# A change to a kernel

A Trainium2 kernel in raw Bass. Each change is traced through the code before it is run; then its result is given, and at the end why.

## The inputs

From the reference program:

~~~python
kernel_name = 'mk_adaln_d1_jaxref_r4_8f7cc7'
_drawn_inputs = setup_inputs
def setup_inputs(seed: int=0):
    np.random.seed(seed)
    _w = jnp.asarray
    def _L0_attn_setup():
        import jax, jax.numpy as jnp
        import numpy as np
        import math
        DIM = 256
        H = 16
        DK = DIM // H
        SEG = 128
        NN = 2
        DIL = 4
        B, L = (2, 2048)
        def _attn(q, k, v):
            scores = jnp.einsum('bshqd,bshkd->bshqk', q, k) / math.sqrt(q.shape[-1])
            a = jax.nn.softmax(scores, axis=-1)
            return jnp.einsum('bshqk,bshkd->bshqd', a, v)
        key = jax.random.key(seed)
        ks = jax.random.split(key, 9)
        scale = 1.0 / math.sqrt(DIM)
        def lin(k):
            return jax.random.normal(k, (DIM, DIM), jnp.float32) * scale
        return {'x': jax.random.normal(ks[0], (B, L, DIM), jnp.float32), 'Wq': lin(ks[1]), 'bq': jnp.zeros((DIM,), jnp.float32), 'Wk': lin(ks[2]), 'bk': jnp.zeros((DIM,), jnp.float32), 'Wv': lin(ks[3]), 'bv': jnp.zeros((DIM,), jnp.float32), 'Wo': lin(ks[4]), 'bo': jnp.zeros((DIM,), jnp.float32)}
    _L0_attn_in = _L0_attn_setup()
    def _L0_ffn_setup():
        import jax, jax.numpy as jnp
        import numpy as np
        B, N, D, E, R, K = (4, 512, 256, 8, 64, 2)
        key = jax.random.key(seed)
        ks = jax.random.split(key, 5)
        scale = 0.02
        return {'x': jax.random.normal(ks[0], (B, N, D), dtype=jnp.float32), 'gate_w': jax.random.normal(ks[1], (D, E), dtype=jnp.float32) * scale, 'Wu': jax.random.normal(ks[2], (E, D, R), dtype=jnp.float32) * scale, 'Wv': jax.random.normal(ks[3], (E, D, R), dtype=jnp.float32) * scale, 'Wo': jax.random.normal(ks[4], (E, R, D), dtype=jnp.float32) * scale}
    _L0_ffn_in = _L0_ffn_setup()
    _L0_c = _w((lambda *s: np.random.randn(*s).astype(np.float32) * 0.05)(8, 256))
    _L0_wmod = _w((lambda *s: np.random.randn(*s).astype(np.float32) * 0.05)(256, 6 * 256) * 256 ** (-0.5))
    _d = {'L0_attn_x': _L0_attn_in['x'], 'L0_attn_Wq': _L0_attn_in['Wq'], 'L0_attn_bq': _L0_attn_in['bq'], 'L0_attn_Wk': _L0_attn_in['Wk'], 'L0_attn_bk': _L0_attn_in['bk'], 'L0_attn_Wv': _L0_attn_in['Wv'], 'L0_attn_bv': _L0_attn_in['bv'], 'L0_attn_Wo': _L0_attn_in['Wo'], 'L0_attn_bo': _L0_attn_in['bo'], 'L0_ffn_gate_w': _L0_ffn_in['gate_w'], 'L0_ffn_Wu': _L0_ffn_in['Wu'], 'L0_ffn_Wv': _L0_ffn_in['Wv'], 'L0_ffn_Wo': _L0_ffn_in['Wo'], 'L0_c': _L0_c, 'L0_wmod': _L0_wmod}
    _x0 = _d['L0_attn_x']
    _d['L0_attn_x'] = jax.random.normal(jax.random.fold_in(jax.random.key(seed), 1), (8, 2048, 256), dtype=_x0.dtype)
    del _x0
    return _d
def setup_inputs(seed=0):
    import zlib
    import numpy as np
    out = dict(_drawn_inputs(seed))
    spreads = {'L0_attn_bq': (0.0, 0.8),
     'L0_attn_bk': (0.0, 0.8),
     'L0_attn_bv': (0.0, 0.1),
     'L0_attn_bo': (0.0, 0.332)}
    factors = {'L0_ffn_gate_w': 8.0, 'L0_ffn_Wu': 8.0, 'L0_ffn_Wv': 8.0, 'L0_ffn_Wo': 8.0}
    for name, (base, spread) in spreads.items():
        noise = np.random.default_rng([zlib.crc32(name.encode()), seed]).standard_normal(out[name].shape)
        drawn = base * np.exp(spread * noise) if base else spread * noise
        out[name] = jnp.asarray(drawn.astype(out[name].dtype))
    for name, factor in factors.items():
        out[name] = (out[name] * factor).astype(out[name].dtype)
    return out
~~~

## The kernel

This version passes the check below. Parts that the changes do not touch are left out, as marked.

~~~python
from contextlib import ExitStack
import concourse.bass as bass
from concourse import mybir
ALU = mybir.AluOpType
ACT = mybir.ActivationFunctionType
AX_X = mybir.AxisListType.X
F32 = mybir.dt.float32
F32R = mybir.dt.float32r
BF16 = mybir.dt.bfloat16
U32 = mybir.dt.uint32
P = 128
DIM = 256
CH = DIM // P
HEADS = 16
DK = DIM // HEADS
HP = HEADS // CH
DIL = 4
ND = P // DIL
NG = 5
NEXP, RANK = 8, 64
ER = NEXP * RANK
EPS = 1e-5
PLACES = 2 * 8 + 2
OWN = NG - 1
STACK = 6 * DK
ROWS = STACK + 2 * NG
Q_PARTS = [0, 0, 1, 0, 2, 1]
K_PARTS = [0, 1, 0, 2, 0, 1]
VW = DK + 1
HC = 32
OW = 4 * VW + HC
RING = 4
PROBS = 4
MOD_LOADS = 3
QKV_LOADS = 8
CONST_LOADS = 24
SILU_READY = 3
QKV_READY = 8
MODS_READY = 10
WEIGHTS_READY = 14
SETUP_V = 31
SETUP_A = 6
ONEHOT_READY = 6
KD_CLEAR = 10
BLOCKS_CLEAR = 11
SETUP_P = 13
def view(ap, dims):
    return bass.AP(ap.tensor, ap.offset, [ap.ap[0]] + [list(d) for d in dims])
def wait(eng, sem, value):
    if not (isinstance(value, int) and value <= 0):
        eng.wait_ge(sem, value)
def wait_apart(eng, sem, value, passed):
    if not (isinstance(value, int) and value <= 0):
        eng.wait_ge(sem, value)
        eng.sem_inc(passed, 1)
def adaln_block(nc, x, wq, bq, wk, bk, wv, bv, wo, bo, gate_w, w_up, w_gate, w_down, c, wmod, out):
    batches, length, _ = x.shape
    segs = length // P
    pairs = batches * segs // 2
    seq_pairs = segs // 2
    seq_shift = seq_pairs.bit_length() - 1
    assert seq_pairs == 1 << seq_shift and pairs % RING == 0 and 2 * RING == 8
    x_pairs = x.rearrange("b (s i p) d -> (b s) p i d", i=2, p=P)
    out_pairs = out.rearrange("b (s i p) d -> (b s) p i d", i=2, p=P)
    ctx = ExitStack()
    with ctx:
        def sb(name, shape, dt=F32):
            return ctx.enter_context(nc.sbuf_tensor(name, shape, dt))
        def sem(name):
            return ctx.enter_context(nc.semaphore(name))
        vseg_words = ND * HEADS * VW
        v_scr = nc.dram_tensor("v_scr", [batches * (segs + 4), ND, HEADS * VW], F32, kind="Internal").ap()
        g_scr = nc.dram_tensor("g_scr", [batches, 3 * DIM], F32, kind="Internal").ap()
# ... lines 74 to 84 left out
        sT_c = sb("sT_c", [P, CH, batches])
        QS = sb("QS", [P, RING, HP, CH, 2 * P], BF16)
        KS = sb("KS", [P, RING, HP, CH, 2 * P], BF16)
        KD = sb("KD", [P, HP * CH, PLACES, ND], BF16)
# ... lines 89 to 144 left out
        ps_m = [ctx.enter_context(nc.psum_tensor(f"ps_m{n}", [P, 512], F32)) for n in range(2)]
        ps_s = [ctx.enter_context(nc.psum_tensor(f"ps_s{n}", [P, 512], F32)) for n in range(2)]
        ps_o = [ctx.enter_context(nc.psum_tensor(f"ps_o{n}", [P, 512], F32)) for n in range(2)]
        ps_d = [ctx.enter_context(nc.psum_tensor(f"ps_d{n}", [P, 512], F32)) for n in range(2)]
# ... lines 149 to 155 left out
        setup_v = sem("setup_v")
        setup_p = sem("setup_p")
# ... lines 158 to 183 left out
        rs1_done = sem("rs1_done")
        h_full = sem("h_full")
        h_evac = sem("h_evac")
        h_split = sem("h_split")
        qk_evac = sem("qk_evac")
        qk_high = sem("qk_high")
        qk_split = sem("qk_split")
        v_evac = sem("v_evac")
        kd_done = sem("kd_done")
# ... lines 193 to 231 left out
        def on(pair):
            return not isinstance(pair, int) or 0 <= pair < pairs
        def done(pair):
            return min(max(pair + 1, 0), pairs) if isinstance(pair, int) else pair + 1
        def rows_of(t, pair):
            if isinstance(pair, int):
                return t[pair]
            return t[bass.ds(pair, 1)].rearrange("a p i d -> (a p) i d")
        def run_steps(eng, step):
            for p in range(-4, pairs + 2):
                step(p, p % RING)
        def seq_of(pair):
            return pair >> seq_shift
        def v_slot(pair):
            return (pair + 2 * seq_of(pair)) * 2 + 2
        @block.sync
        def _(sp):
            loads = 0
            def const_load(dst, src, loaded=const_in):
                sp.dma_start(dst, src).then_inc(loaded, 16)
                return 1
            def staged(at, n):
                return stage[:, at:at + n]
            wmod_by_rows = wmod.rearrange("(k p) n -> p k n", p=P)
# ... lines 256 to 280 left out
            for j in range(HP):
                for k in range(CH):
                    row = (2 * j + k) % HP * DK
                    loads += const_load(stage_o[row:row + DK, (j // 4) * DIM:(j // 4 + 1) * DIM],
                                        wo[(k * HP + j) * DK:(k * HP + j + 1) * DK, :])
            loads += const_load(bo8[:, :], bass.AP(bo.tensor, 0, [[0, batches], [1, DIM]]))
            loads += const_load(gatew[:, :, :], gate_w.rearrange("(k p) e -> p k e", p=P))
            assert loads == CONST_LOADS
            sp.wait_ge(setup_p, BLOCKS_CLEAR)
            for e in (0, segs + 2):
                sp.dma_start(bass.AP(v_scr.tensor, e * vseg_words,
                                     [[HEADS * VW, 2 * ND], [(segs + 4) * vseg_words, batches], [1, HEADS * VW]]),
                             view(v_blk[0:2 * ND, 0, 0, 0, 0:1], [(0, batches), (1, HEADS * VW)])
                             ).then_inc(pads_out, 16)
            def maxima(pair, u, i):
                wait_apart(sp, mT_evac, 2 * pair + i + 1, settled)
                wait_apart(sp, m_in[i], 32 * pair, settled)
                for a in range(2):
                    row = STACK + a * NG
                    sp.dma_start(QS[row:row + NG, u, :, :, i * P:(i + 1) * P].rearrange("g j k q -> g (j k) q"),
                                 mT[0:NG * HEADS, a, :]).then_inc(m_in[i], 16)
            def stacks(pair, u, n):
                if pair == 1 and n == 0:
                    sp.wait_ge(setup_v, WEIGHTS_READY)
                if pair == 2 and n == 0:
                    sp.wait_ge(setup_v, SETUP_V)
                wait_apart(sp, qk_split, 2 * pair + n + 1, settled)
                wait_apart(sp, ss_done, 16 * (pair - RING + 1), settled)
                wait_apart(sp, stack_in[n], 96 * pair, settled)
                dst = (QS, KS)[n]
                for blk, part in enumerate((Q_PARTS, K_PARTS)[n]):
                    sp.dma_start(dst[blk * DK:(blk + 1) * DK, u, :, :, :].rearrange("c j k t -> c j (k t)"),
                                 parts[:, n, part, :]).then_inc(stack_in[n], 16)
            def load_x(p, u):
                wait_apart(sp, x_loaded, 16 * p, settled)
                wait_apart(sp, xT_done, p - 1, settled)
                sp.dma_start(x_in[:, u % 2, :, :], rows_of(x_pairs, p)).then_inc(x_loaded, 16)
            def step(p, u):
                if RING <= p < pairs - RING:
                    load_x(p + 4, u)
                if p == 1:
                    sp.wait_ge(gates_out, 16)
                if p == -1:
                    sp.wait_ge(pads_out, 32)
                if on(p - 1):
                    wait_apart(sp, res_loaded, 32 * (p - 1), settled)
                    wait_apart(sp, stored, 16 * (p - 2), settled)
                    sp.dma_start(x_res[:, (u + 1) % 2, :, :], rows_of(x_pairs, p - 1)).then_inc(res_loaded, 16)
                    sp.dma_start(gates[:, (u + 1) % 2, :],
                                 bass.AP(g_scr.tensor, seq_of(p - 1) * (3 * DIM), [[0, P], [1, 3 * DIM]])
                                 ).then_inc(res_loaded, 16)
                if on(p):
                    wait_apart(sp, v_out, 16 * done(p + 1), settled)
                    wait_apart(sp, vblk_done, 2 * p, settled)
                    load_near_v(1, v_slot(p) + 1)
                if on(p + 1):
                    wait_apart(sp, v_out, 16 * done(p + 2), settled)
                    wait_apart(sp, vblk_done, 2 * p + 1, settled)
                    load_near_v(0, v_slot(p + 1))
                if on(p):
                    maxima(p, u, 1)
                a = (u + 3) % RING
                if on(p + 3):
                    for n in range(2):
                        stacks(p + 3, a, n)
                        if n == 0 and isinstance(p, int) and p < RING - 1 and on(p + 5):
                            load_x(p + 5, u + 1)
                if on(p + 1):
                    maxima(p + 1, (u + 1) % RING, 0)
                if on(p - 2):
                    wait_apart(sp, res_done, p - 1, settled)
                    sp.dma_start(rows_of(out_pairs, p - 2), x_res[:, u % 2, :, :]).then_inc(stored, 16)
                if on(p + 3):
                    wait_apart(sp, v_out, 16 * (p + 3), settled)
                    wait_apart(sp, v_evac, p + 4, settled)
                    at = v_slot(p + 3)
                    sp.dma_start(
                        bass.AP(v_scr.tensor, at * vseg_words, [[HEADS * VW, ND], [vseg_words, 2], [1, HEADS * VW]]),
                        v_own[0:P:DIL, a, :, :, :].rearrange("p i h w -> p i (h w)")).then_inc(v_out, 16)
                if p == -1:
                    sp.dma_start(g_scr, gates8[:, :]).then_inc(gates_out, 16)
            def neighbours(slot):
                return bass.AP(v_scr.tensor, (slot - 2) * vseg_words,
                               [[3 * vseg_words, 2], [HEADS * VW, ND], [1, HEADS * VW]])
            def load_near_v(i, slot):
                for half in range(2):
                    sp.dma_start(v_dil[half * 2 * ND:(half + 1) * 2 * ND, i, :],
                                 neighbours(slot + half)).then_inc(vdil_in[i], 16)
            run_steps(sp, step)
            sp.wait_ge(stored, 16 * pairs)
            sp.wait_ge(v_out, 16 * pairs)
            for n in range(2):
                sp.wait_ge(m_in[n], 32 * pairs)
                sp.wait_ge(stack_in[n], 96 * pairs)
        @block.tensor
        def _(pe):
            def split_mm(dst, stat, mov, first, last):
                (s_hi, s_lo), (m_hi, m_lo) = stat, mov
                nc.tensor.matmul(dst, s_hi, m_hi, start=first, stop=False)
                nc.tensor.matmul(dst, s_hi, m_lo, start=False, stop=False)
                return nc.tensor.matmul(dst, s_lo, m_hi, start=False, stop=last)
            def w(at, n):
                return w_hi[:, at:at + n], w_lo[:, at:at + n]
            mods = stage[:, 5120:8192].rearrange("p (k n) -> p k n", k=CH)
            def modulations(first):
                for n, m in ((0, 1), (1, 0)) if first else ((2, 4), (3, 3)):
                    for k in range(CH):
                        at = (n * CH + k) * batches
                        for kk in range(CH):
                            col = m * DIM + k * P
                            mm = nc.tensor.matmul(ps_m[0][:, at:at + batches], mods[:, kk, col:col + P],
                                                  sT_c[:, kk, :], start=(kk == 0), stop=(kk == CH - 1))
                mm.then_inc(setup_t, 1)
            def gate_rows():
                for n, m in enumerate((2, 5)):
                    for kk in range(CH):
                        mm = nc.tensor.matmul(ps_m[1][0:batches, n * DIM:(n + 1) * DIM], sT_c[:, kk, :],
                                              mods[:, kk, m * DIM:(m + 1) * DIM],
                                              start=(kk == 0), stop=(kk == CH - 1))
                mm.then_inc(setup_t, 1)
            pe.wait_ge(setup_a, 2)
            pe.wait_ge(mods_in, 16 * MOD_LOADS)
            modulations(True)
            pe.wait_ge(setup_p, KD_CLEAR)
            def bank_left(p, last, *before):
                wait(pe, *last)
                if not 2 * RING <= p < pairs - 2 * RING:
                    for use in before:
                        wait(pe, *use)
            def x_transposed(p, u):
                pe.wait_ge(ln1_done, p + 1)
                bank_left(p, (s2_done, 2 * done(p - 5)), (qk_evac, 2 * done(p - 1)))
                for k in range(CH):
                    for i in range(2):
                        mm = nc.tensor.transpose(ps_d[0][:, (2 * k + i) * P:(2 * k + i + 1) * P],
                                                 x_in[:, u % 2, i, k * P:(k + 1) * P], ident[:, :])
                mm.then_inc(xT_done, 1)
# ... lines 418 to 437 left out
            def experts_transposed(p, i):
                pe.wait_ge(s3_done, 2 * p + i + 1)
                if i == 0:
                    pe.wait_ge(s1_done, 2 * p + 2)
                else:
                    pe.wait_ge(sT_split, 2 * p + 1)
                for e in range(4):
                    mm = nc.tensor.transpose(ps_d[1][:, e * P:(e + 1) * P], s_act[:, i, e * P:(e + 1) * P],
                                             ident[:, :])
                mm.then_inc(sT_done, 1)
            def project(p, n):
                pe.wait_ge(h_split, p + 1)
                if p == 0 and n == 0:
                    pe.wait_ge(setup_v, QKV_READY)
                if n == 1:
                    bank_left(p, (mT_evac, 2 * done(p - 3)), (qk_evac, 2 * p + 1))
# ... lines 454 to 485 left out
            def g_transposed(p):
                pe.wait_ge(ln2_done, p + 1)
                pe.wait_ge(mT_evac, min(2 * p + 5, 2 * pairs) if isinstance(p, int) else 2 * p + 5)
                for k in range(CH):
                    for i in range(2):
# ... lines 491 to 493 left out
            def gate_logits(p):
                pe.wait_ge(g_evac, p + 1)
                for i in range(2):
                    for kk in range(CH):
                        mm = nc.tensor.matmul(lgts[:, i * NEXP:(i + 1) * NEXP], g32[:, kk, i * P:(i + 1) * P],
                                              gatew[:, kk, :], start=(kk == 0), stop=(kk == CH - 1))
                mm.then_inc(lg_done, 1)
            def experts_up(p, i, n):
# ... lines 502 to 504 left out
                elif n == 0:
                    bank_left(p, (y_done, done(p - 1)), (oT_split, p + 1))
                else:
                    pe.wait_ge(lg_read, p + 1)
                for kk in range(CH):
                    mm = split_mm(ps_d[1 - n][:, :],
                                  (g_hi[:, kk, i * P:(i + 1) * P], g_lo[:, kk, i * P:(i + 1) * P]),
                                  w(2048 + 1024 * n + 512 * kk, ER), kk == 0, kk == CH - 1)
                mm.then_inc(uv_done, 1)
            def near_keys(rows, j, k, r):
                return KD[0:rows, 2 * j + k, 2 * r:2 * r + 4, :].rearrange("p s n -> p (s n)")
            def scores_for_max(p, u, t):
                i, j = divmod(t, HP)
                if t == 0 and p == 0:
                    pe.wait_ge(setup_v, SETUP_V)
                if t == 0:
                    pe.wait_ge(stack_in[0], 96 * (p + 1))
                    pe.wait_ge(stack_in[1], 96 * (p + 1))
                    pe.wait_ge(kd_done, min(2 * p + 3, 2 * pairs) if isinstance(p, int) else 2 * p + 3)
                if t == HP:
                    pe.wait_ge(kd_done, 2 * done(p + 1))
                wait(pe, max_done, 16 * p + t - 1)
                bank = ps_m[t % 2]
                own = slice(i * P, (i + 1) * P)
                for k in range(CH):
                    q = QS[0:STACK, u, j, k, own]
                    nc.tensor.matmul(bank[:, 2 * k * P:(2 * k + 1) * P], q, KS[0:STACK, u, j, k, own],
                                     start=True, stop=True)
                    mm = nc.tensor.matmul(bank[:, (2 * k + 1) * P:(2 * k + 2) * P], q,
                                          near_keys(STACK, j, k, 2 * u + i), start=True, stop=True)
                mm.then_inc(sm_done, 1)
            def scores_for_exp(p, u, t):
                i, j = divmod(t, HP)
                if t == 0 and p == 0:
                    pe.wait_ge(setup_a, SETUP_A)
                    pe.wait_ge(const_in, 16 * CONST_LOADS)
                if j == 0:
                    pe.wait_ge(m_in[i], 32 * (p + 1))
                wait(pe, exp_done, 16 * p + t - 1)
                bank = ps_s[t % 2]
                own = slice(i * P, (i + 1) * P)
                for k in range(CH):
                    q = QS[0:ROWS, u, j, k, own]
                    nc.tensor.matmul(bank[:, 2 * k * P:(2 * k + 1) * P], KS[0:ROWS, u, j, k, own], q,
                                     start=True, stop=True)
                    mm = nc.tensor.matmul(bank[:, (2 * k + 1) * P:(2 * k + 2) * P],
                                          near_keys(ROWS, j, k, 2 * u + i), q, start=True, stop=True)
                mm.then_inc(ss_done, 1)
            def probs_times_v(p, u, t):
# ... lines 554 to 563 left out
                for k in range(CH):
# ... lines 565 to 569 left out
                    if n == 7:
                        mm = nc.tensor.matmul(bank[:, at + 4 * VW:at + NG * VW], pr[:, 0, :],
                                              v_own[:, u, i, k * HP + j, :], start=True, stop=True)
                if t % 2 and n < 7:
                    for h in range(4):
                        half, k = divmod(h, CH)
                        v = v_own[:, u, i, k * HP + j - 1 + half, 0:1]
                        mm = nc.tensor.matmul(bank[h * HC:(h + 1) * HC, 512 - P:512], view(v, [(1, HC)]),
                                              probs[:, (t - 1 + half) % PROBS, k, 0, :], start=True, stop=True)
                mm.then_inc(av_done, 1)
            def own_transposed(p, n):
                pe.wait_ge(own_evac, 7 * p + n + 1)
                nc.tensor.transpose(view(ps_o[n % 2][:, 4 * VW:4 * VW + 1], [(OW, 4), (1, HC)]),
                                    own_sb[:, n % 2, :], ident[:, :]).then_inc(own_back, 1)
            def step(p, u):
                for t in range(16):
                    if t in (0, 2) and on(p - 2):
                        experts_transposed(p - 2, t // 2)
                    if t == 1 and on(p + 3):
                        x_transposed(p + 3, (u + 3) % RING)
                    if t == 2 and p == -2:
                        pe.wait_ge(const_in, 16 * CONST_LOADS)
                        modulations(False)
                        gate_rows()
                    if t == 4 and on(p + 3):
                        project_v(p + 3)
                    if t == 4 and on(p):
                        maxima_transposed(p, 1)
                    if t == 5 and on(p - 1):
                        o_transposed(p - 1)
                    if t == 5 and on(p + 3):
                        project(p + 3, 1)
                    if t == 7 and on(p - 1):
                        project_out(p - 1)
                    if t in (8, 9) and on(p - 2):
                        down(p - 2, t - 8)
                    if t == 10 and on(p - 1):
                        g_transposed(p - 1)
                    if t >= 12 and on(p - 1):
                        experts_up(p - 1, (t - 12) // 2, t % 2)
                    if on(p):
                        scores_for_exp(p, u, t)
                    if on(p + 1):
                        scores_for_max(p + 1, (u + 1) % RING, t)
                    if t == 9 and on(p + 1):
                        maxima_transposed(p + 1, 0)
                    if t >= 2 and on(p):
                        probs_times_v(p, u, t - 2)
                    if t < 2 and on(p - 1):
                        probs_times_v(p - 1, (u + 3) % RING, t + 14)
                    if t == 0 and on(p - 1):
                        own_transposed(p - 1, 6)
                    if t >= 4 and t % 2 == 0 and on(p):
                        own_transposed(p, (t - 4) // 2)
                    if t == 3 and on(p + 3):
                        project(p + 3, 0)
                    if t == 11 and on(p - 1):
                        gate_logits(p - 1)
            run_steps(pe, step)
        @block.scalar
        def _(act):
            act.wait_ge(mods_in, 16 * MOD_LOADS)
            nc.scalar.activation(sT_c[:, :, :], cT[:, :, :], ACT.Tanh, scale=0.5).then_inc(setup_a, 1)
            act.wait_ge(setup_v, SILU_READY)
            nc.scalar.activation(sT_c[:, :, :], sT_c[:, :, :], ACT.Copy, scale=0.5).then_inc(setup_a, 1)
            def near_rows(near):
                nc.scalar.activation(KD[STACK:P, :, near:PLACES:4, :],
                                     view(v_ring[STACK:P, 0, 2 * HEADS * VW:2 * HEADS * VW + 1],
                                          [(0, HEADS), (0, (PLACES - near + 3) // 4), (0, ND)]),
                                     ACT.Identity, bias=onehot[STACK:P, near:near + 1]).then_inc(setup_a, 1)
            act.wait_ge(setup_p, KD_CLEAR)
            for near in range(2):
                near_rows(near)
            act.wait_ge(setup_v, MODS_READY)
            def mod(n, k, pair):
                return modT[:, bass.ds((n * CH + k) * batches + seq_of(pair), 1)]
# ... lines 646 to 672 left out
            def exps(p, t):
                act.wait_ge(ss_done, 16 * p + t + 1)
                wait(act, av_done, 16 * p + t - PROBS + (1 if t % 2 else 2))
                nc.scalar.activation(probs[:, t % PROBS, :, :, :].rearrange("p k n q -> p (k n q)"),
                                     ps_s[t % 2][:, :], ACT.Exp).then_inc(exp_done, 1)
            def own_copy(p, n):
                act.wait_ge(av_done, 16 * p + 2 * n + 2)
                wait(act, own_back, 7 * p + n - 1)
                nc.scalar.activation(own_sb[:, n % 2, :], ps_o[n % 2][:, 512 - P:512],
                                     ACT.Copy).then_inc(own_evac, 1)
            def max_evac(p, i):
                act.wait_ge(mT_done, 2 * p + i + 1)
                wait(act, m_in[1 - i], 32 * (p + i))
                nc.scalar.activation(mT[0:NG * HEADS, :, :].rearrange("p a q -> p (a q)"),
                                     maxT.bitcast(BF16), ACT.Copy).then_inc(mT_evac, 1)
            def qk_copy(p, n):
                act.wait_ge(qkv_done, 3 * p + 2 * n + 1)
                wait(act, qk_split, 2 * (p - 1) + n + 1)
                for k in range(CH):
                    ins = nc.scalar.activation(qk32[:, n, k, :], ps_d[0][:, k * 2 * P:(k + 1) * 2 * P], ACT.Identity,
                                               scale=(0.25, 1.0)[n], bias=bqk[:, n, k:k + 1])
                ins.then_inc(qk_evac, 1)
            def high_copy(p, n):
                act.wait_ge(qk_evac, 2 * p + n + 1)
                wait(act, stack_in[n], 96 * p)
                nc.scalar.activation(parts[:, n, 0, :], qk32[:, n, :, :].rearrange("p k t -> p (k t)"),
                                     ACT.Copy).then_inc(qk_high, 1)
            def s_copy(p, i):
                act.wait_ge(sT_done, 2 * p + i + 1)
                wait(act, down_done, p)
                nc.scalar.activation(sT_hi[:, i, :, :].rearrange("p e t -> p (e t)"), ps_d[1][:, :],
                                     ACT.Copy).then_inc(sT_evac, 1)
            def tanh_u(p, i):
                act.wait_ge(uv_done, 4 * p + 2 * i + 1)
                wait(act, s1_done, 2 * p + i)
                nc.scalar.activation(th[:, :], ps_d[1][:, :], ACT.Tanh, scale=0.5).then_inc(th_done, 1)
            def step(p, u):
                for t in range(16):
                    if t == 0 and on(p - 1):
                        own_copy(p - 1, 6)
                    if t >= 4 and t % 2 == 0 and on(p):
                        own_copy(p, (t - 4) // 2)
                    if t == 4 and on(p):
                        max_evac(p, 1)
                    if t == 4 and on(p + 3):
                        high_copy(p + 3, 0)
                    if t == 15 and p == -3:
                        for near in range(2, 4):
                            near_rows(near)
                    if t in (0, 2) and on(p - 2):
                        s_copy(p - 2, t // 2)
                    if t == 1 and on(p + 3):
                        act.wait_ge(xT_done, p + 4)
                        wait(act, qkv_done, 3 * (p + 3))
                        modulated(p + 3, 0, h32, h_hi, h_full).then_inc(h_evac, 1)
                    if t == 5 and on(p - 1):
                        act.wait_ge(oT_done, p)
                        wait(act, attn_done, p - 1)
                        nc.scalar.activation(oT_hi[:, :, :].rearrange("p k t -> p (k t)"), ps_d[1][:, :],
                                             ACT.Copy).then_inc(oT_evac, 1)
                    if t == 5 and on(p + 3):
                        qk_copy(p + 3, 1)
                    if t == 9 and on(p + 1):
                        max_evac(p + 1, 0)
                    if t == 10 and on(p - 1):
                        act.wait_ge(gT_done, p)
                        wait(act, uv_done, 4 * (p - 1))
                        modulated(p - 1, 2, g32, g_hi, g_full).then_inc(g_evac, 1)
                    if t in (12, 14) and on(p - 1):
                        tanh_u(p - 1, (t - 12) // 2)
                    if t == 13 and on(p - 1):
                        act.wait_ge(dlt_done, p)
                        nc.scalar.activation(ed[:, :], dlt[:, :], ACT.Exp).then_inc(ed_done, 1)
                    if on(p):
                        exps(p, t)
                    if t == 3 and on(p + 3):
                        qk_copy(p + 3, 0)
                    if t == 7 and on(p + 2):
                        if isinstance(p, int) and p == -2:
                            near_copy(0, 0, 0)
                        near_copy(p + 2, (u + 2) % RING, 1)
                    if t == 6 and on(p + 3):
                        high_copy(p + 3, 1)
                    if t == 6 and on(p):
                        v_blocks(p, 1)
                    if t == 11 and on(p + 1):
                        v_blocks(p + 1, 0)
                    if t == 14 and on(p + 3) and not (isinstance(p, int) and p == -3):
                        near_copy(p + 3, (u + 3) % RING, 0)
            run_steps(act, step)
        @block.vector
        def _(dve):
            setup = [0]
            def setup_inc(ins):
                ins.then_inc(setup_v, 1)
                setup[0] += 1
                dve.wait_ge(setup_v, setup[0])
            setup_inc(nc.vector.memset(v_own[:, :, :, :, DK:VW], 1.0))
            setup_inc(nc.vector.memset(v_ring[:, :, 2 * HEADS * VW:2 * HEADS * VW + 16], 0.0))
# ... lines 772 to 777 left out
            def ordered(w):
                return w[:, 0:2 * CH * DIM].rearrange("p (b c j) -> p b c j", c=DK, j=HP)
            def low(at, raw):
                n = raw.shape[-1]
                return nc.vector.tensor_tensor(w_lo[:, at:at + n], raw, w_hi[:, at:at + n].bitcast(F32), ALU.subtract)
            def qkv_weights():
                dve.wait_ge(qkv_in, 16 * QKV_LOADS)
                setup_inc(nc.vector.tensor_copy(ordered(w_hi), by_channel))
                setup_inc(nc.vector.tensor_tensor(ordered(w_lo), by_channel, ordered(w_hi).bitcast(F32),
                                                  ALU.subtract))
                setup_inc(nc.vector.tensor_copy(w_hi[:, values], stage[:, values]))
                setup_inc(low(2 * CH * DIM, stage[:, values]))
                setup_inc(nc.vector.tensor_scalar(bqk[:, 0, :], bqk[:, 0, :], 0.25, None, ALU.mult))
                assert setup[0] == QKV_READY
            def modulations(first):
                half = CH * batches
                for n in range(2) if first else range(2, 4):
                    setup_inc(nc.vector.tensor_scalar(modT[:, n * half:(n + 1) * half],
                                                      ps_m[0][:, n * half:(n + 1) * half],
                                                      1.0 if n % 2 == 0 else 0.0, None, ALU.add))
            def other_weights():
                dve.wait_ge(const_in, 16 * CONST_LOADS)
                rest = slice(2048, 5120)
                setup_inc(nc.vector.tensor_copy(w_hi[:, 1536:2048], stage_o))
                setup_inc(nc.vector.tensor_copy(w_hi[:, rest], stage[:, rest]))
                setup_inc(low(1536, stage_o))
                setup_inc(low(2048, stage[:, rest]))
                assert setup[0] == WEIGHTS_READY
            def gate_rows():
                raw = gates8[:, 0:2 * DIM]
                setup_inc(nc.vector.tensor_copy(raw, ps_m[1][0:batches, :]))
                setup_inc(nc.vector.tensor_scalar(gtmp[:, 0, :], raw, 0.25, None, ALU.max))
                setup_inc(nc.vector.scalar_tensor_tensor(out=gtmp[:, 0, :], in0=raw, scalar=0.0, in1=gtmp[:, 0, :],
                                                         op0=ALU.is_ge, op1=ALU.mult))
                setup_inc(nc.vector.tensor_scalar(gtmp[:, 1, :], raw, -0.25, None, ALU.min))
                setup_inc(nc.vector.scalar_tensor_tensor(out=gtmp[:, 1, :], in0=raw, scalar=0.0, in1=gtmp[:, 1, :],
                                                         op0=ALU.is_lt, op1=ALU.mult))
                setup_inc(nc.vector.tensor_tensor(raw, gtmp[:, 0, :], gtmp[:, 1, :], ALU.add))
                setup_inc(nc.vector.tensor_tensor(gates8[:, 2 * DIM:3 * DIM], gates8[:, 0:DIM], bo8[:, :], ALU.mult))
            def own_rows():
                dve.wait_ge(setup_p, SETUP_P)
                for u in range(RING):
                    rows = KS[STACK:P, u, :, :, :].rearrange("p j k t -> p (j k t)")
                    setup_inc(nc.vector.tensor_scalar(rows, rows, onehot[STACK:P, OWN:NG], None, ALU.add))
            def block_sums():
                dve.wait_ge(pads_out, 32)
                for g in range(4):
                    setup_inc(nc.vector.memset(v_blk[g * ND:(g + 1) * ND, :, :, g, DK:VW], 4.0))
            def layer_norm_stats(src, st, mv, ve, free_sem, free_val, own, at, done):
                for i in range(2):
                    nc.vector.bn_stats(st[:, i, :], src(i)).then_inc(own, 1)
                wait_apart(dve, own, at + 2, settled)
                for i in range(2):
                    nc.vector.bn_aggr(mv[:, i, :], st[:, i, :]).then_inc(own, 1)
                dve.wait_ge(own, at + 4)
                wait(dve, free_sem, free_val)
                nc.vector.tensor_scalar(ve[:, :], mv[:, :, 1], EPS, None, ALU.add).then_inc(done, 1)
            def norm1_stats(p, u):
                dve.wait_ge(x_loaded, 16 * (p + 1))
                layer_norm_stats(lambda i: x_in[:, u % 2, i, :], st1, mv1, ve1, rs1_done, p, own_ln1, 4 * p, ln1_var)
            def norm1(p, u):
                dve.wait_ge(rs1_done, p + 1)
                for i in range(2):
                    ins = nc.vector.tensor_scalar(x_in[:, u % 2, i, :], x_in[:, u % 2, i, :], mv1[:, i, 0:1],
                                                  rs1[:, i:i + 1], ALU.subtract, ALU.mult)
                ins.then_inc(ln1_done, 1)
# ... lines 844 to 867 left out
            def normalise(p, n):
                if n < 7:
                    dve.wait_ge(own_back, 7 * p + n + 1)
                else:
                    dve.wait_ge(av_done, 16 * p + 2 * n + 2)
                i, jj = divmod(n, 4)
                if jj == 0:
                    wait(dve, osum_done, 2 * p + i)
                bank = ps_o[n % 2]
                r = rsum[:, n % 2, :]
                nc.vector.reciprocal(r.rearrange("p (h g) -> p h g", h=4),
                                     view(bank[:, DK:DK + 1], [(OW, 4), (VW, NG)])).then_inc(own_nm, 1)
                dve.wait_ge(own_nm, 8 * p + n + 1)
                nc.vector.tensor_tensor(o_grp[:, 4 * jj:4 * jj + 4, :, :],
                                        view(bank[:, 0:1], [(OW, 4), (VW, NG), (1, DK)]),
                                        view(r, [(NG, 4), (1, NG), (0, DK)]), ALU.mult).then_inc(norm_done, 1)
# ... lines 884 to 900 left out
            def norm2_stats(p, u):
                dve.wait_ge(x1_done, p + 1)
                layer_norm_stats(lambda i: x_res[:, u % 2, i, :], st2, mv2, ve2, rs2_done, p, own_ln2, 4 * p, ln2_var)
# ... lines 904 to 953 left out
            def low_part(dst, full, high, done):
                nc.vector.tensor_tensor(dst, full, high.bitcast(F32), ALU.subtract).then_inc(done, 1)
            def flat(t):
                return t.rearrange("p k t -> p (k t)")
            def s_low(p, i):
                dve.wait_ge(sT_evac, 2 * p + i + 1)
                low_part(flat(sT_lo[:, i, :, :]), ps_d[1][:, :], flat(sT_hi[:, i, :, :]), sT_split)
            def step(p, u):
                for t in range(16):
                    if t == 15 and p == -3:
                        other_weights()
                    if t == 15 and p == -2:
                        dve.wait_ge(setup_t, 3)
                        modulations(False)
                        gate_rows()
                        own_rows()
                        block_sums()
                        assert setup[0] == SETUP_V
                    if t == 4 and p == 0:
                        dve.wait_ge(gates_out, 16)
                    if t == 0 and on(p - 2):
                        gated_v(p - 2, 1)
                    if t == 0 and on(p):
                        max_parts(p, 1)
                    if t in (0, 2) and on(p - 2):
                        s_low(p - 2, t // 2)
                    if t == 1 and on(p - 1):
# ... lines 981 to 1008 left out
                    if t == 4 and on(p + 3):
                        v_copy(p + 3, (u + 3) % RING)
                    if t >= 5 and t % 2 and on(p):
                        normalise(p, (t - 5) // 2)
                    if on(p + 1):
                        maxima(p + 1, t)
                    if t == 1 and on(p - 1):
                        normalise(p - 1, 7)
            norm1_stats(0, 0)
            norm1(0, 0)
            qkv_weights()
            dve.wait_ge(setup_t, 1)
            modulations(True)
            assert setup[0] == MODS_READY
            run_steps(dve, step)
        @block.gpsimd
        def _(pool):
            nc.gpsimd.memset(onehot[:, :], 0.0).then_inc(setup_p, 1)
            nc.gpsimd.memset(ident[:, :], 0.0).then_inc(setup_p, 1)
            nc.gpsimd.memset(identb[:, :], 0.0).then_inc(setup_p, 1)
            nc.gpsimd.memset(neg_half[:, :], -0.5).then_inc(setup_p, 1)
            pool.wait_ge(setup_p, 4)
            count = 4
            for a in range(2):
                nc.gpsimd.affine_select(out=onehot[STACK:P, :], in_=onehot[STACK:P, :], compare_op=ALU.not_equal,
                                        fill=1.0, base=-a * NG, pattern=[[-1, NG]],
                                        channel_multiplier=1).then_inc(setup_p, 1)
                count += 1
                pool.wait_ge(setup_p, count)
            assert count == ONEHOT_READY
            for m in (ident, identb):
                nc.gpsimd.affine_select(out=m[:, :], in_=m[:, :], compare_op=ALU.not_equal, fill=1.0, base=0,
                                        pattern=[[-1, P]], channel_multiplier=1).then_inc(setup_p, 1)
            nc.gpsimd.iota(iota8[:, :], pattern=[[1, NEXP]], base=0, channel_multiplier=0,
                           allow_small_or_imprecise_dtypes=True).then_inc(setup_p, 1)
            nc.gpsimd.memset(view(KD[0:STACK, 0, 0, 0:2].bitcast(F32), [(PLACES * ND // 2, HEADS), (1, 3 * ND // 2)]),
                             0.0).then_inc(setup_p, 1)
            nc.gpsimd.memset(v_blk[:, :, :, :, :], 0.0).then_inc(setup_p, 1)
            def clear_own_rows(first):
                nc.gpsimd.memset(view(KS[STACK:P, first, 0, 0, 0:2].bitcast(F32), [(1, 4096)]),
                                 0.0).then_inc(setup_p, 1)
            pool.wait_ge(setup_p, BLOCKS_CLEAR)
            def qk_parts(p, n):
                pool.wait_ge(qk_high, 2 * p + n + 1)
                x32 = qk32[:, n, :, :].rearrange("p k t -> p (k t)")
                high, mid, low = (parts[:, n, s, :] for s in range(3))
                at = 2 * (2 * p + n)
                nc.gpsimd.tensor_tensor(x32, x32, high, ALU.subtract).then_inc(own_qk, 1)
                wait_apart(pool, own_qk, at + 1, settled)
                nc.gpsimd.tensor_scalar(mid, x32, 1.0, 0.0, ALU.mult, ALU.add).then_inc(own_qk, 1)
                pool.wait_ge(own_qk, at + 2)
                nc.gpsimd.tensor_tensor(low, x32, mid, ALU.subtract).then_inc(qk_split, 1)
            def sum_groups(p, i):
                pool.wait_ge(norm_done, 8 * p + 4 * i + 4)
                wait(pool, oT_done, p)
                at = 2 * (2 * p + i)
                o = o_grp
                nc.gpsimd.tensor_tensor(o[:, :, 0:2, :], o[:, :, 0:2, :], o[:, :, 2:4, :],
                                        ALU.add).then_inc(own_os, 1)
                pool.wait_ge(own_os, at + 1)
                nc.gpsimd.tensor_tensor(o_sum[:, i, :, :], o[:, :, 0, :], o[:, :, 1, :],
                                        ALU.add).then_inc(own_os, 1)
                pool.wait_ge(own_os, at + 2)
                nc.gpsimd.tensor_tensor(o_sum[:, i, :, :], o_sum[:, i, :, :], o[:, :, 4, :],
                                        ALU.add).then_inc(osum_done, 1)
            def flat(t):
                return t[:, :, :].rearrange("p k t -> p (k t)")
            def expert_weight(p, i):
                pool.wait_ge(s2_done, 2 * p + i + 1)
                pool.wait_ge(w_done, p + 1)
                nc.gpsimd.tensor_tensor(s_act[:, i, :].rearrange("p (e r) -> p e r", e=NEXP),
                                        s_act[:, i, :].rearrange("p (e r) -> p e r", e=NEXP),
                                        view(wexp[:, i, 0:1], [(1, NEXP), (0, RANK)]),
                                        ALU.mult).then_inc(s3_done, 1)
            def last_sum(p, u):
                pool.wait_ge(y_done, p + 1)
                nc.gpsimd.tensor_tensor(x_res[:, u % 2, :, :], x_res[:, u % 2, :, :], y32[:, :, :],
                                        ALU.add).then_inc(res_done, 1)
            def inv_std(ve, rs, var, p, done):
                pool.wait_ge(var, p + 1)
                nc.gpsimd.tensor_tensor(rs[:, :], ve[:, :], neg_half[:, :], ALU.pow).then_inc(done, 1)
            def step(p, u):
                for t in range(16):
                    if t == 0 and on(p - 2):
                        expert_weight(p - 2, 1)
                    if t == 1 and on(p + 3):
                        pool.wait_ge(h_evac, p + 4)
                        wait(pool, qkv_done, 3 * (p + 3))
                        nc.gpsimd.tensor_tensor(flat(h_lo), flat(h32), flat(h_hi).bitcast(F32),
                                                ALU.subtract).then_inc(h_split, 1)
                    if t == 2 and on(p - 1):
                        sum_groups(p - 1, 1)
                    if t == 3 and on(p - 1):
                        pool.wait_ge(res_loaded, 32 * p)
                        r = (u + 1) % 2
                        nc.gpsimd.tensor_tensor(x_res[:, r, :, :], x_res[:, r, :, :],
                                                view(gates[:, r, 2 * DIM:2 * DIM + 1], [(0, 2), (1, DIM)]),
                                                ALU.add).then_inc(xb_done, 1)
                    if t == 4 and on(p + 4):
                        inv_std(ve1, rs1, ln1_var, p + 4, rs1_done)
                    if t == 7 and p in (-4, -2):
                        pool.wait_ge(*((rs1_done, 1) if p == -4 else (qk_split, 4)))
                        clear_own_rows(p + 4)
                        pool.wait_ge(setup_p, SETUP_P if p == -2 else SETUP_P - 1)
                    if t in (4, 6) and on(p + 3):
                        qk_parts(p + 3, (t - 4) // 2)
                    if t == 8 and on(p - 1):
                        inv_std(ve2, rs2, ln2_var, p - 1, rs2_done)
                    if t == 10 and on(p - 2):
                        last_sum(p - 2, u)
                    if t == 12 and on(p):
                        sum_groups(p, 0)
                    if t == 14 and on(p - 1):
                        expert_weight(p - 1, 0)
            run_steps(pool, step)
_INS = ["L0_attn_x", "L0_attn_Wq", "L0_attn_bq", "L0_attn_Wk", "L0_attn_bk", "L0_attn_Wv", "L0_attn_bv",
        "L0_attn_Wo", "L0_attn_bo", "L0_ffn_gate_w", "L0_ffn_Wu", "L0_ffn_Wv", "L0_ffn_Wo", "L0_c", "L0_wmod"]
_OUTS = [((8, 2048, 256), "float32")]
def kernel(**inputs):
# ... lines 1128 to 1133 left out
    for name in _INS:
        a = _np.ascontiguousarray(inputs[name])
        arrays[f"in_{name}_dram"] = a
        args.append(nc.dram_tensor(f"in_{name}_dram", a.shape, _mybir.dt.from_np(a.dtype), kind="ExternalInput").ap())
    for i, (shape, dtype) in enumerate(_OUTS):
        dt = _mybir.dt.from_np(_np.dtype(dtype))
        args.append(nc.dram_tensor(f"out_{i}_dram", shape, dt, kind="ExternalOutput").ap())
# ... lines 1141 to 1145 left out
~~~

## The check

Each version is built for the chip and then run in the instruction-level simulator with its race detector on. The run must end, and the outputs must be finite and agree with the reference within bounds. A version can fail by a data race, a semaphore race, a deadlock, NaN or inf, wrong values, a read of memory that it has not written, or a refusal by the build. The simulator fills memory that was never written with NaN and refuses most reads of bytes that still belong to an earlier tile.

## Change 1, to the kernel above

~~~diff
--- before.py
+++ after.py
@@ -35,9 +35,10 @@
 QKV_LOADS = 8
 CONST_LOADS = 24
 SILU_READY = 3
-QKV_READY = 8
-MODS_READY = 10
+MODS_READY = 5
+QKV_READY = 10
 WEIGHTS_READY = 14
+OTHERS_READY = 29
 SETUP_V = 31
 SETUP_A = 6
 ONEHOT_READY = 6
@@ -303,7 +304,7 @@
                 if pair == 1 and n == 0:
                     sp.wait_ge(setup_v, WEIGHTS_READY)
                 if pair == 2 and n == 0:
-                    sp.wait_ge(setup_v, SETUP_V)
+                    sp.wait_ge(setup_v, OTHERS_READY)
                 wait_apart(sp, qk_split, 2 * pair + n + 1, settled)
                 wait_apart(sp, ss_done, 16 * (pair - RING + 1), settled)
                 wait_apart(sp, stack_in[n], 96 * pair, settled)
@@ -515,8 +516,6 @@
                 return KD[0:rows, 2 * j + k, 2 * r:2 * r + 4, :].rearrange("p s n -> p (s n)")
             def scores_for_max(p, u, t):
                 i, j = divmod(t, HP)
-                if t == 0 and p == 0:
-                    pe.wait_ge(setup_v, SETUP_V)
                 if t == 0:
                     pe.wait_ge(stack_in[0], 96 * (p + 1))
                     pe.wait_ge(stack_in[1], 96 * (p + 1))
@@ -536,6 +535,7 @@
             def scores_for_exp(p, u, t):
                 i, j = divmod(t, HP)
                 if t == 0 and p == 0:
+                    pe.wait_ge(setup_v, SETUP_V)
                     pe.wait_ge(setup_a, SETUP_A)
                     pe.wait_ge(const_in, 16 * CONST_LOADS)
                 if j == 0:
@@ -587,7 +587,7 @@
                         experts_transposed(p - 2, t // 2)
                     if t == 1 and on(p + 3):
                         x_transposed(p + 3, (u + 3) % RING)
-                    if t == 2 and p == -2:
+                    if t == 6 and p == -2:
                         pe.wait_ge(const_in, 16 * CONST_LOADS)
                         modulations(False)
                         gate_rows()
@@ -686,6 +686,8 @@
                 nc.scalar.activation(mT[0:NG * HEADS, :, :].rearrange("p a q -> p (a q)"),
                                      maxT.bitcast(BF16), ACT.Copy).then_inc(mT_evac, 1)
             def qk_copy(p, n):
+                if p == 0:
+                    act.wait_ge(setup_v, QKV_READY)
                 act.wait_ge(qkv_done, 3 * p + 2 * n + 1)
                 wait(act, qk_split, 2 * (p - 1) + n + 1)
                 for k in range(CH):
@@ -716,9 +718,8 @@
                         max_evac(p, 1)
                     if t == 4 and on(p + 3):
                         high_copy(p + 3, 0)
-                    if t == 15 and p == -3:
-                        for near in range(2, 4):
-                            near_rows(near)
+                    if t == 2 and p in (-2, -1):
+                        near_rows(p + 4)
                     if t in (0, 2) and on(p - 2):
                         s_copy(p - 2, t // 2)
                     if t == 1 and on(p + 3):
@@ -814,9 +815,9 @@
                                                          op0=ALU.is_lt, op1=ALU.mult))
                 setup_inc(nc.vector.tensor_tensor(raw, gtmp[:, 0, :], gtmp[:, 1, :], ALU.add))
                 setup_inc(nc.vector.tensor_tensor(gates8[:, 2 * DIM:3 * DIM], gates8[:, 0:DIM], bo8[:, :], ALU.mult))
-            def own_rows():
-                dve.wait_ge(setup_p, SETUP_P)
-                for u in range(RING):
+            def own_rows(first):
+                dve.wait_ge(setup_p, SETUP_P if first else SETUP_P - 1)
+                for u in range(first, first + 2):
                     rows = KS[STACK:P, u, :, :, :].rearrange("p j k t -> p (j k t)")
                     setup_inc(nc.vector.tensor_scalar(rows, rows, onehot[STACK:P, OWN:NG], None, ALU.add))
             def block_sums():
@@ -960,14 +961,16 @@
                 low_part(flat(sT_lo[:, i, :, :]), ps_d[1][:, :], flat(sT_hi[:, i, :, :]), sT_split)
             def step(p, u):
                 for t in range(16):
-                    if t == 15 and p == -3:
+                    if t == 15 and p == -2:
                         other_weights()
-                    if t == 15 and p == -2:
                         dve.wait_ge(setup_t, 3)
                         modulations(False)
                         gate_rows()
-                        own_rows()
                         block_sums()
+                        own_rows(0)
+                        assert setup[0] == OTHERS_READY
+                    if t == 15 and p == -1:
+                        own_rows(2)
                         assert setup[0] == SETUP_V
                     if t == 4 and p == 0:
                         dve.wait_ge(gates_out, 16)
@@ -1016,10 +1019,10 @@
                         normalise(p - 1, 7)
             norm1_stats(0, 0)
             norm1(0, 0)
-            qkv_weights()
             dve.wait_ge(setup_t, 1)
             modulations(True)
             assert setup[0] == MODS_READY
+            qkv_weights()
             run_steps(dve, step)
         @block.gpsimd
         def _(pool):
@@ -1106,10 +1109,10 @@
                                                 ALU.add).then_inc(xb_done, 1)
                     if t == 4 and on(p + 4):
                         inv_std(ve1, rs1, ln1_var, p + 4, rs1_done)
-                    if t == 7 and p in (-4, -2):
-                        pool.wait_ge(*((rs1_done, 1) if p == -4 else (qk_split, 4)))
-                        clear_own_rows(p + 4)
-                        pool.wait_ge(setup_p, SETUP_P if p == -2 else SETUP_P - 1)
+                    if t == 2 and p in (-2, -1):
+                        pool.wait_ge(h_split, p + 4)
+                        clear_own_rows(2 * p + 4)
+                        pool.wait_ge(setup_p, SETUP_P if p == -1 else SETUP_P - 1)
                     if t in (4, 6) and on(p + 3):
                         qk_parts(p + 3, (t - 4) // 2)
                     if t == 8 and on(p - 1):
~~~

### Trace

1. Hunks in order.
 - Constants: MODS_READY 5, QKV_READY 10, new OTHERS_READY 29, all on `setup_v`.
 - SP: `stacks` for pair 2 waits 29 instead of 31.
 - PE: `scores_for_max` loses its SETUP_V wait; `scores_for_exp` gains one. The second `modulations`/`gate_rows` (ps_m[0], ps_m[1]) move from t=2 to t=6 of p=-2.
 - ACT: `qk_copy` for pair 0 waits QKV_READY. `near_rows(2)` and `near_rows(3)` (KD rows 96:128) move to t=2 of p=-2 and p=-1.
 - DVE: `own_rows` is split in two. `other_weights` moves from p=-3 to p=-2. `block_sums` comes earlier. `modulations(True)` precedes `qkv_weights`.
 - Pool: `clear_own_rows` moves to p=-2 and p=-1, behind `h_split`.

2. `setup_v` counts. SILU_READY is 3; the first modulations add 2, giving 5. `qkv_weights` adds 5, giving 10. `other_weights` adds 4, giving 14. The second modulations give 16 and `gate_rows`, with seven increments, gives 23. `block_sums` gives 27, `own_rows(0)` 29, `own_rows(2)` 31. All five printed asserts hold, and each `setup_inc` waits for its own value, so no increment overlaps another.

3. `setup_p` and `setup_a`. Pool reaches 11 at v_blk, then 12 at p=-2 and 13 at p=-1. `clear_own_rows(2 * p + 4)` takes 0 and then 2. A KS slot is 8*2*256 bf16 = 2048 fp32 words, so 4096 words cover two slots. `own_rows(0)` waits 12 and `own_rows(2)` waits 13, which match. The two `h_split` waits are for 2 and 3, each incremented by Pool's own t=1. `near_rows(p + 4)` gives 2 and 3, so `setup_a` ends at 6, the value `scores_for_exp` awaits.

4. Is bqk scaled before pair 0 uses it? ACT's MODS_READY wait now proves only 5. The new `act.wait_ge(setup_v, QKV_READY)` proves 10, which includes the bqk multiply. PE's first `project` also waits for 10. Closed.

5. Does `near_rows(3)` at p=-1 still read zeros? It reads v_ring at column 544, which `nc.vector.memset(v_ring[:, :, 2 * HEADS * VW:...+16], 0.0)` filled. One v_own slot is 2*16*17 = 544 words, so this looks like padding behind it; the declaration is left out. KD rows 96:128 have only one later printed reader, `near_keys(ROWS, ...)`, behind `setup_a` 6. `scores_for_max` reads rows 0:96 only.

6. Can the moved DVE work deadlock? SP at p=-2 blocks on 14 in `stacks(1, ...)` before `load_x(3)`. DVE must reach t=15 of p=-2 without x pair 3. Pool's `inv_std` uses pair p+4 at t=4, so step -2 concerns pair 2, loaded in SP's step -3; the DVE lines themselves are left out. DVE then waits `setup_t` 3, which PE posts at t=6 of p=-2. Before that PE needs `project(1, 1)` and ACT's `qk_copy(1, 0)` at t=3, neither of which needs stack 1. `pads_out` needs only v_blk cleared. SP's 29 comes from the same DVE block. PE's wait for 31 at p=0 needs DVE at p=-1 t=15, which needs, among others, scores that PE issues in p=-1. No cycle appears in the printed lines.

7. Stage reuse. The declaration of `stage` is left out. Its 8192 fp32 words equal the bytes of QS, which would explain the guards. Pair 1 waits 14, after `rest` was read. Pair 2 waits 29, after `setup_t` 3, hence after PE finished with `mods`. The g_scr store at p=-1 follows the wait for 29 on the same SP queue, and gates8 is complete at 23. What `stage_o` occupies is left out, so its later read cannot be judged.

8. What did the removed wait in `scores_for_max` protect? Its operands are rows 0:96 of QS, KS and KD, covered by `stack_in` and `kd_done`. Its destination is `bank = ps_m[t % 2]`. The setup uses the same banks: PE `modulations(False)` writes ps_m[0] and `gate_rows` writes ps_m[1]; DVE reads them through `setup_inc(nc.vector.tensor_scalar(modT[...], ps_m[0][...]...))` and `nc.vector.tensor_copy(raw, ps_m[1][0:batches, :])`. Both reads happen at t=15 of p=-2, at counts 15 to 17.
 The old wait for 31 put both reads before the first score. The new code has the wait for 31 in `scores_for_exp` at p=0, sixteen score steps later.

9. Which waits remain before PE's first score at p=-1, t=0?
 - `stack_in[0]` and `stack_in[1]` at 96: pair 0, issued in SP's step -3. No tie to DVE's t=15 of step -2.
 - `kd_done` at min(3, 2*pairs) = 3: this appears to be near_copy(1, 1, 0), issued by ACT at t=14 of p=-2. near_copy is left out. If it waits for pair 1's stack, the chain reaches SP's WEIGHTS_READY wait, which is 14. The ps_m reads come after 14.
 - `max_done`: for t=0 the value is -1 and for t=1 it is 0; `wait` drops both.
 - Between `gate_rows` at t=6 of p=-2 and t=0 of p=-1, PE issues nothing else that waits.
 At t=1 `x_transposed(2)` waits `ln1_done` 3. By step 6 that is posted in DVE's step -2; its t is left out, but it would have to come after the gate read to help, and it could not help ps_m[0] at t=0.

10. Does another mechanism order them? PE posts `setup_t` 3 and DVE waits for it; that is write before read. The reverse edge, DVE's read before PE's overwrite, has no semaphore. The first score writes columns 0:128 of ps_m[0] with `start=True`, over the modulation columns 32:64 DVE reads. The Trainium skill's PSUM page says a TensorE write and a VectorE read of one bank and quadrant at once raise a collision, and asks for a semaphore guard per bank. The pair-1 stack transfers may delay PE enough in time, but this delay is no ordering. With `kd_done` met, PE may overwrite ps_m[0] while DVE is at count 14.
 ps_m[1] has the same gap at t=1 unless `ln1_done` 3 covers it.

11. Other moves: KS rows 96:128 of slots 0 and 1 are final at 29, and of slots 2 and 3 at 31, before any `scores_for_exp`. The v_blk columns DK:VW are set before 31. The t=6 matmuls overwrite ps_m[0] columns past those of the first modulations, which DVE read before its loop. No further fault shows.

12. Weighing: counts, clears and operands line up. The open place is the write-after-read on ps_m[0], and likely ps_m[1], once the SETUP_V wait leaves `scores_for_max`. The only way out would be an edge inside near_copy, and nothing printed suggests one later than 14. The forecast is a data race reported at the first scores of pair 0.

Verdict before the run: it fails with a data race (chance of passing: 24 in 100).

### Result

The version failed with a data race.

~~~text
PsumBankConflict: PSUM bank conflict (core 0): PE WRITE(ps_m0) and the earlier DVE READ(ps_m0) both use PSUM bank 0, partitions 0-31, and nothing orders them: the earlier instruction is DVE instruction #39 and engine PE is only synchronized with DVE instructions through #37.
Prior Instruction I-40699 : DVE TensorScalarPtr wait:S[setup_v]>=15 out=[dt.float32@modT_set+48:[[65, 128], [1, 16]]] in=[dt.float32@ps_m0_set+48:[[512, 128], [1, 16]], 0] op0=AluOpType.add reverse0=False op1=AluOpType.bypass reverse1=False apply_transpose=False is_tensor_scalar_addr=False is_scalar_tensor_tensor=False is_tensor_tensor_scan=False negate_second_output=False  update:S[setup_v]++1
Current Instruction I-4466 :  PE Matmult wait:S[kd_done]>=3 out=[dt.float32@ps_m0_set:[[512, 128], [1, 128]]] in=[dt.bfloat16@KS_set:[[16384, 96], [1, 128]], dt.bfloat16@QS_set:[[16384, 96], [1, 128]]] start_tensor_calc=True stop_tensor_calc=True tile_size=(128, 128) tile_position=(0, 0) 
~~~

## Trying a fix

Steps 8 to 10 found this: PE's score, waiting `kd_done` 3, overwrites `ps_m0` columns 0:128; DVE #39, waiting `setup_v` 15, reads columns 48:64. PE knows DVE through #37. A wait for OTHERS_READY also covers the `ps_m[1]` read at 17.

~~~diff
--- before.py
+++ after.py
@@ -517,4 +517,6 @@
             def scores_for_max(p, u, t):
                 i, j = divmod(t, HP)
+                if t == 0 and p == 0:
+                    pe.wait_ge(setup_v, OTHERS_READY)
                 if t == 0:
                     pe.wait_ge(stack_in[0], 96 * (p + 1))
~~~

Count 29 follows all reads of both setup banks, so every first score comes after them. The wait cannot close a cycle in the printed lines: DVE reaches 29 in its step -2, using PE's `setup_t` 3, Pool's `setup_p` 12 and the earlier pad stores, none from PE's step -1. Count 31 stays at the exp scores. The risk is a later fault hidden so far, in the moved clears or in left-out aliases; a pass is likely. Chance of passing: 83 in 100.

The patched version passed the check.

The pass confirms that the wait at 29 orders DVE's setup reads before the first maxima score; the patched version was not run on a chip. It cures the fault, but with more order than needed: the printed reads end at 17, so by the printed lines a wait for 17 at the same place would do; that version was not run. It gives up the overlap of those scores with the rest of `gate_rows`, `block_sums` and `own_rows(0)`; `own_rows(2)` stays free. The run does not separate the two banks.

## Why change 1 failed

The deciding rule is that two engines' accesses to one PSUM bank and partition group need an order between them; it comes from the message and the Trainium skill's PSUM page. Before the change, `pe.wait_ge(setup_v, SETUP_V)` in `scores_for_max` gave that order. The page reports `PSUM_COLLISION` and wrong read data when such accesses overlap, and an early score would also overwrite the modulations before DVE reads them, so a run on a chip could end with that error and wrong values.

The trace in hindsight. The forecast was right. Step 8 decided it by asking what the removed wait guarded besides the operands, and step 9 by listing the waits left before the first score. The result fits step 9's guess that left-out `near_copy` leads back to the wait for 14, since the order it gave PE stopped short of the bank read.

The claim about `ps_m[1]` rested on left-out DVE lines for `ln1_done` and stays open for the failing version, since the message names only `ps_m0`. In the patched version count 29 covers that read whatever those lines say. Steps 5 and 7 also leaned on unprinted declarations of `v_ring`, `stage` and `stage_o`; the patched version's pass shows no fault there in the simulator.

To carry over. When a setup wait is moved later or deleted, list every PSUM bank that setup work shares with the code behind it. Check that the consumer's reads, and not only the operands' writes, are ordered before the bank's next matmul.
